# A change to a kernel

A Trainium2 kernel in Tile for eight cores. Each change is traced through the code before it is run; then its result is given, and at the end why.

## The inputs

From the reference program:

~~~python
kernel_name = 'mk_seq_postln_d1_jaxref_r8_1ee1c7'
~~~

The reference program's inputs, by name, type and shape, before any split over the cores:

~~~text
L0_attn_x: bfloat16 [16, 256, 128]
L0_attn_Wq: bfloat16 [128, 128]
L0_attn_Wk: bfloat16 [128, 128]
L0_attn_Wv: bfloat16 [128, 128]
L0_attn_Wo: bfloat16 [128, 128]
L0_attn_bo: bfloat16 [128]
L0_ffn_ln1_g: bfloat16 [128]
L0_ffn_ln1_b: bfloat16 [128]
L0_ffn_ln2_g: bfloat16 [128]
L0_ffn_ln2_b: bfloat16 [128]
L0_ffn_wq: bfloat16 [128, 128]
L0_ffn_bq: bfloat16 [128]
L0_ffn_wk: bfloat16 [128, 128]
L0_ffn_bk: bfloat16 [128]
L0_ffn_wv: bfloat16 [128, 128]
L0_ffn_bv: bfloat16 [128]
L0_ffn_wo: bfloat16 [128, 128]
L0_ffn_bo: bfloat16 [128]
L0_ffn_gate_w: bfloat16 [128, 8]
L0_ffn_gate_b: bfloat16 [8]
L0_ffn_w1: bfloat16 [8, 128, 512]
L0_ffn_b1: bfloat16 [8, 512]
L0_ffn_w2: bfloat16 [8, 512, 128]
L0_ffn_b2: bfloat16 [8, 128]
~~~

## The kernel

This version passes the check below.

~~~python
import contextlib
import numpy as np
from concourse import mybir
BF = mybir.dt.bfloat16
FH = mybir.dt.float16
F32 = mybir.dt.float32
ACTF = mybir.ActivationFunctionType
ALU = mybir.AluOpType
AX = mybir.AxisListType
P = 128
EPS = 1e-5
SCALE = 8.0 ** -0.5
SHIFT = -32.0
BIG = 1e30
def input_shard_spec():
    return {"L0_attn_x": (("core_a", "core_b", "hbm"), None, None)}
def kernel(tc, ins, outs):
    nc = tc.nc
    a = lambda n: ins["L0_attn_" + n]
    f = lambda n: ins["L0_ffn_" + n]
    out = outs[0]
    with contextlib.ExitStack() as st:
        const = st.enter_context(tc.sbuf_pool(name="const", bufs=1))
        work = st.enter_context(tc.sbuf_pool(name="work", bufs=2))
        ppool = st.enter_context(tc.sbuf_pool(name="ppool", bufs=12))
        midp = st.enter_context(tc.sbuf_pool(name="midp", bufs=4))
        psS = st.enter_context(tc.psum_pool(name="psS", bufs=3))
        psO = st.enter_context(tc.psum_pool(name="psO", bufs=2))
        psG = st.enter_context(tc.psum_pool(name="psG", bufs=3))
        ctab = np.zeros((P, 12), np.float32)
        for p in range(P):
            ctab[p, (p // 8) % 4] = 1.0
        ctab[:, 4:12] = 8.0 - np.arange(8)
        ctab_d = nc.inline_tensor(ctab)
        identb = const.tile([P, P], BF, name="identb")
        identh = const.tile([P, P], FH, name="identh")
        for t in (identb, identh):
            nc.gpsimd.memset(t[:], 0.0)
            nc.gpsimd.affine_select(
                out=t[:], in_=t[:], compare_op=ALU.not_equal, fill=1.0, base=0, pattern=[[-1, P]], channel_multiplier=1
            )
        MASK_PE = (0,1,2,3,4,5,6,7)
        maskneg = const.tile([P, P], BF, name="maskneg")
        nc.gpsimd.memset(maskneg[:], 0.0)
        nc.gpsimd.affine_select(
            out=maskneg[:],
            in_=maskneg[:],
            compare_op=ALU.is_ge,
            fill=-BIG,
            base=0,
            pattern=[[1, P]],
            channel_multiplier=-1,
        )
        wz = const.tile([P, 512], BF, name="wz")
        nc.vector.memset(wz[:].bitcast(F32), 0.0)
        KTq = []
        for b in range(2):
            t = const.tile([P, 4, 256], FH, name=f"KTq{b}")
            nc.vector.memset(t[:].rearrange("p j k -> p (j k)").bitcast(F32), 0.0)
            KTq.append(t)
        x_sb = const.tile([P, 4, P], BF, name="x_sb")
        xv = a("x").rearrange("b (c p) d -> p b c d", p=P)
        nc.sync.dma_start(out=x_sb[:, 0:2, :], in_=xv[:, 0])
        W = {}
        ct = const.tile([P, 12], F32, name="ct")
        for nm, eng in (("Wq", nc.sync), ("Wk", nc.scalar), (None, nc.sync), ("Wv", nc.scalar)):
            if nm is None:
                eng.dma_start(out=ct[:], in_=ctab_d[:, :])
                continue
            W[nm] = const.tile([P, P], BF, name="W_" + nm)
            eng.dma_start(out=W[nm][:], in_=a(nm)[:, :])
        hm, ew = ct[:, 0:4], ct[:, 4:12]
        nc.sync.dma_start(out=x_sb[:, 2:4, :], in_=xv[:, 1])
        W["Wo"] = const.tile([P, P], BF, name="W_Wo")
        nc.sync.dma_start(out=W["Wo"][:], in_=a("Wo")[:, :])
        def row_bc(src, n, name, eng):
            t = const.tile([P, n], BF, name=name)
            eng.dma_start(out=t[:], in_=src.rearrange("(o n) -> o n", o=1).broadcast_to([P, n]))
            return t
        bo_bc = row_bc(a("bo"), P, "bo_bc", nc.sync)
        col = {}
        def ld_col(nm):
            col[nm] = const.tile([P, 1], BF, name="c_" + nm)
            nc.sync.dma_start(out=col[nm][:], in_=f(nm).rearrange("(p o) -> p o", o=1))
        ld_col("ln1_g")
        ld_col("ln1_b")
        for nm in ("wk", "wq", "wv", "wo"):
            W[nm] = const.tile([P, P], BF, name="W_" + nm)
            nc.sync.dma_start(out=W[nm][:], in_=f(nm)[:, :])
            if nm == "wk":
                ld_col("bk")
            if nm == "wq":
                ld_col("bq")
        bv_bc = row_bc(f("bv"), P, "bv_bc", nc.sync)
        bof_bc = row_bc(f("bo"), P, "bof_bc", nc.sync)
        ld_col("ln2_g")
        ld_col("ln2_b")
        gb_bc = row_bc(f("gate_b"), 8, "gb_bc", nc.sync)
        gw = const.tile([P, 8], BF, name="gw")
        nc.sync.dma_start(out=gw[:], in_=f("gate_w")[:, :])
        w1 = const.tile([P, 8, 512], BF, name="w1")
        w2 = const.tile([P, 8, 4, P], BF, name="w2")
        b2 = const.tile([8, P], BF, name="b2")
        V = {}
        for L in range(2):
            for b in range(2):
                V[L, b] = const.tile([P, 2, 16, 9], FH, name=f"V{L}{b}")
                nc.gpsimd.memset(V[L, b][:, :, :, 8:9], 1.0)
        ones = const.tile([P, P], BF, name="ones")
        nc.gpsimd.memset(ones[:], 1.0 / P)
        mhalf = const.tile([P, 4], F32, name="mhalf")
        nc.gpsimd.memset(mhalf[:], -0.5)
        nc.sync.dma_start(out=b2[:], in_=f("b2")[:, :])
        b1r = const.tile([32, P], BF, name="b1r")
        nc.sync.dma_start(out=b1r[:], in_=f("b1").rearrange("e (c f) -> (e c) f", f=P))
        for q in range(4):
            nc.sync.dma_start(out=w1[:, 2 * q : 2 * q + 2], in_=f("w1")[2 * q : 2 * q + 2].rearrange("e h f -> h e f"))
            nc.sync.dma_start(
                out=w2[:, 2 * q : 2 * q + 2], in_=f("w2")[2 * q : 2 * q + 2].rearrange("e (c f) h -> f e c h", f=P)
            )
        ohp = []
        for u in range(4):
            t = const.tile([P, P], BF, name=f"ohp{u}")
            nc.gpsimd.memset(t[:], 0.0)
            ohp.append(t)
        def mm(o, l, r, start=True, stop=True):
            nc.tensor.matmul(o, l, r, start=start, stop=stop, skip_group_check=True)
        def transposed(src, ident, dt, n):
            ps = psG.tile([P, n, P], dt, name="tp", tag="G")
            for t in range(n):
                nc.tensor.transpose(ps[:, t, :], src[:, t, :], ident[:])
            return ps[:].rearrange("p t q -> p (t q)")
        quad = [slice(32 * j, 32 * j + 32) for j in range(4)]
        QK = {}
        def qkv0(b, hT):
            QT = work.tile([P, 256], FH, name="QT", tag="QT")
            QTm = work.tile([P, 4, 256], FH, name="QTm", tag="QTm")
            pq = psG.tile([P, 256], F32, name="q", tag="G")
            mm(pq[:], W["Wq"][:], hT[:])
            pk = psG.tile([P, 256], F32, name="k", tag="G")
            mm(pk[:], W["Wk"][:], hT[:])
            nc.vector.tensor_copy(QT[:], pq[:])
            if b == 0:
                for j in range(4):
                    nc.scalar.activation(KTq[b][quad[j], j], pk[quad[j]], ACTF.Copy)
                for i in range(4):
                    nc.vector.tensor_scalar(QTm[:, i], QT[:], hm[:, i : i + 1], None, ALU.mult)
            else:
                KT = work.tile([P, 256], FH, name="KT", tag="KT")
                nc.vector.tensor_copy(KT[:], pk[:])
                nc.vector.tensor_copy(KTq[b][quad[0], 0], KT[quad[0]])
                for i in range(4):
                    nc.vector.tensor_scalar(QTm[:, i], QT[:], hm[:, i : i + 1], None, ALU.mult)
                for j in range(1, 4):
                    nc.vector.tensor_copy(KTq[b][quad[j], j], KT[quad[j]])
            QK[0, b] = (QTm, KTq[b])
            yield
            pv = psG.tile([P, 2, P], F32, name="vps", tag="G")
            for t in range(2):
                mm(pv[:, t], hT[:, t * P : (t + 1) * P], W["Wv"][:])
            nc.vector.tensor_copy(V[0, b][:, :, :, 0:8], pv[:].rearrange("p t (h d) -> p t h d", d=8))
            yield
        def qkv1(b, t, hT):
            if t == 0:
                QK[1, b] = (work.tile([P, 4, 256], FH, name="QTm1", tag="QTm1"), KTq[b])
            QTm = QK[1, b][0]
            ts = slice(t * P, (t + 1) * P)
            pqk = psG.tile([P, 2, P], F32, name="qk", tag="G")
            mm(pqk[:, 1], W["wk"][:], hT[:, ts])
            mm(pqk[:, 0], W["wq"][:], hT[:, ts])
            KT = work.tile([P, P], FH, name="KT1", tag="KT1")
            nc.vector.tensor_scalar(KT[:], pqk[:, 1], col["bk"][:], None, ALU.add)
            QT = work.tile([P, P], FH, name="QT1", tag="QT1")
            nc.vector.tensor_scalar(QT[:], pqk[:, 0], col["bq"][:], None, ALU.add)
            nc.vector.tensor_copy(KTq[b][quad[0], 0, ts], KT[quad[0]])
            for j in range(1, 4):
                nc.gpsimd.tensor_copy(KTq[b][quad[j], j, ts], KT[quad[j]])
            for i in range(4):
                nc.vector.tensor_scalar(QTm[:, i, ts], QT[:], hm[:, i : i + 1], None, ALU.mult)
            yield
            pv = psG.tile([P, P], F32, name="vps", tag="G")
            mm(pv[:], ones[:], bv_bc[:], stop=False)
            mm(pv[:], hT[:, ts], W["wv"][:], start=False)
            o_ap = V[1, b][:, t, :, 0:8]
            src = pv[:].rearrange("p (h d) -> p h d", d=8)
            if b == 0:
                nc.scalar.activation(o_ap, src, ACTF.Copy)
            else:
                nc.vector.tensor_copy(o_ap, src)
            yield
        recs = const.tile([P, 8, 16], F32, name="recs")
        nrec = [0]
        def normalize(O, nq):
            n0 = nrec[0]
            nrec[0] = (n0 + nq) % 8
            rec = recs[:, n0 : n0 + nq]
            nc.vector.reciprocal(rec, O[:, :, :, 8])
            ctx = work.tile([P, nq, P], FH, name="ctx", tag="ctx")
            for t in range(nq):
                nc.vector.tensor_tensor(
                    ctx[:, t].rearrange("p (h d) -> p h d", d=8),
                    O[:, t, :, 0:8],
                    rec[:, t].unsqueeze(2).broadcast_to([P, 16, 8]),
                    ALU.mult,
                )
            return ctx
        def proj_out(ret, ctx, n, wo, res, bias):
            ps = psG.tile([P, n, P], F32, name="po", tag="G")
            for t in range(n):
                mm(ps[:, t], *res(t), start=(t == 0), stop=False)
                mm(ps[:, t], ones[:], bias[:], start=False, stop=False)
            ctxT = work.tile([P, n * P], FH, name="ctxT", tag="ctxT")
            nc.vector.tensor_copy(ctxT[:], transposed(ctx, identh, FH, n))
            yield
            for t in range(n):
                mm(ps[:, t], ctxT[:, t * P : (t + 1) * P], wo[:], start=False)
            ret.append(ps)
            yield
        def ln_stats(y, n):
            mv = work.tile([P, n, 2], F32, name="mv", tag="mv")
            for t in range(n):
                bn = work.tile([P, 6], F32, name="bn", tag="bn")
                nc.vector.bn_stats(bn[:], y[:, t])
                nc.vector.bn_aggr(mv[:, t], bn[:])
            return mv
        def exps(S, **kw):
            Pt = ppool.tile([P, 4, P], BF, name="Pt", tag="Pt")
            nc.scalar.activation(Pt[:].rearrange("p c q -> p (c q)"), S[:], ACTF.Exp, scale=SCALE, **kw)
            return Pt
        def causal(v, pat):
            nc.gpsimd.affine_select(
                out=v, in_=v, compare_op=ALU.is_ge, fill=0.0, base=0, pattern=pat + [[1, P]], channel_multiplier=-1
            )
        OO, PP = {}, {}
        def S_step(s, part=None):
            L, v = divmod(s, 8) if s < 8 else (1, s - 8)
            u, j = divmod(v, 4)
            b = u if L == 0 else u // 2
            qt = u % 2
            QTm, Kq = QK[L, b]
            tiles = PP.setdefault(s, {})
            if L == 0:
                src = [(kt, q) for kt, q in ((0, 0), (0, 1), (1, 1))]
            else:
                src = [(kt, qt) for kt in range(2)]
            for n, (kt, q) in enumerate(src):
                if part is not None and n != part:
                    continue
                S = psS.tile([P, 512], F32, name="S", tag="S")
                on_pe = L == 0 and kt == q and s in MASK_PE
                if on_pe:
                    mm(S[:], identb[:], maskneg[:].unsqueeze(1).broadcast_to([P, 4, P]), stop=False)
                mm(S[:], Kq[:, j, kt * P : (kt + 1) * P], QTm[:, :, q * P : (q + 1) * P], start=not on_pe)
                if L == 0:
                    Pt = exps(S)
                    if kt == q and not on_pe:
                        causal(Pt[:], [[0, 4]])
                else:
                    Pt = exps(S, bias=SHIFT)
                tiles[n] = Pt
        def warm(rhs=None):
            rhs = wz[:] if rhs is None else rhs
            t = psS.tile([P, 512], F32, name="warm", tag="S")
            n = rhs.shape[-1]
            mm(t[:, 0:n], rhs[:, 0:P], rhs)
        def PV_step(s, part=None):
            L, v = divmod(s, 8) if s < 8 else (1, s - 8)
            u, j = divmod(v, 4)
            b = u if L == 0 else u // 2
            Vt = V[L, b]
            T = PP[s]
            for t in range(2) if L == 0 else range(1):
                if part is not None and t != part:
                    continue
                key = (0, u, t) if L == 0 else (1, u)
                if j == 0:
                    OO[key] = psO.tile([P, 1, 16, 9], F32, name="O", tag="O")
                O = OO[key]
                for i in range(4):
                    h = 4 * j + i
                    if L == 0 and t == 0:
                        mm(O[:, 0, h], T[0][:, i], Vt[:, 0, h])
                    else:
                        lo, hi = (1, 2) if L == 0 else (0, 1)
                        mm(O[:, 0, h], T[lo][:, i], Vt[:, 0, h], stop=False)
                        mm(O[:, 0, h], T[hi][:, i], Vt[:, 1, h], start=False)
        live = {}
        x1s, lows = [None] * 2, {}
        def stage_a(b):
            xT = work.tile([P, 256], BF, name="xT", tag="xT")
            live["x"] = xT[:]
            nc.vector.tensor_copy(xT[:], transposed(x_sb[:, 2 * b : 2 * b + 2], identb, BF, 2))
            yield
            yield from qkv0(b, xT)
        def stage_c(b, t):
            ctx = normalize(OO[0, b, t], 1)
            ret = []
            yield from proj_out(ret, ctx, 1, W["Wo"], lambda _: (identb[:], x_sb[:, 2 * b + t]), bo_bc)
            ps = ret[0]
            if t == 0:
                lows[b] = (
                    work.tile([P, 2, 2], F32, name="mvc", tag="mvc"),
                    work.tile([P, 2], F32, name="q", tag="q"),
                    work.tile([P, 2], F32, name="r", tag="r"),
                    work.tile([P, 2, P], FH, name="xh", tag="xh"),
                    work.tile([P, 256], FH, name="hT", tag="hT"),
                )
            mv, q, r, xh, hT = lows[b]
            bn = work.tile([P, 6], F32, name="bn", tag="bn")
            nc.vector.bn_stats(bn[:], ps[:, 0])
            nc.vector.bn_aggr(mv[:, t], bn[:])
            nc.vector.tensor_scalar(q[:, t : t + 1], mv[:, t, 1:2], 1.0 + EPS, EPS * EPS, ALU.mult, ALU.add)
            nc.gpsimd.tensor_tensor(r[:, t : t + 1], q[:, t : t + 1], mhalf[:, 0:1], ALU.pow)
            nc.vector.tensor_scalar(xh[:, t], ps[:, 0], mv[:, t, 0:1], r[:, t : t + 1], ALU.subtract, ALU.mult)
            ts = slice(t * P, (t + 1) * P)
            nc.vector.tensor_scalar(
                hT[:, ts],
                transposed(xh[:, t : t + 1], identh, FH, 1),
                col["ln1_g"][:],
                col["ln1_b"][:],
                ALU.mult,
                ALU.add,
            )
            live["xh"], live["hT"] = xh[:, t], hT[:, ts]
            yield
            yield from qkv1(b, t, hT)
        def stage_c2(b):
            mv, q, r, xh, _ = lows[b]
            r0 = work.tile([P, 2], F32, name="r0", tag="r0")
            nc.vector.tensor_scalar(r0[:], mv[:, :, 1], EPS, None, ALU.add)
            nc.gpsimd.tensor_tensor(r0[:], r0[:], mhalf[:, 0:2], ALU.pow)
            nc.gpsimd.tensor_tensor(r[:], r[:], q[:], ALU.mult)
            nc.gpsimd.tensor_tensor(r0[:], r0[:], r[:], ALU.mult)
            x1 = const.tile([P, 2, P], FH, name=f"x1_{b}")
            for t in range(2):
                (nc.vector if b == 0 else nc.gpsimd).tensor_scalar(x1[:, t], xh[:, t], r0[:, t : t + 1], None, ALU.mult)
            x1s[b] = x1
        def rstd(mv):
            r = work.tile([P, 1], F32, name="r2", tag="r2")
            nc.vector.tensor_scalar(r[:], mv[:, 0, 1:2], EPS, None, ALU.add)
            nc.gpsimd.tensor_tensor(r[:], r[:], mhalf[:, 0:1], ALU.pow)
            return r
        G = {}
        def stage_e(u):
            b, qt = u // 2, u % 2
            ctx = normalize(OO[1, u], 1)
            ret = []
            yield from proj_out(ret, ctx, 1, W["wo"], lambda t: (identh[:], x1s[b][:, qt]), bof_bc)
            ps = ret[0]
            mv = ln_stats(ps, 1)
            r = rstd(mv)
            xh = work.tile([P, 1, P], FH, name="xh2", tag="xh2")
            nc.vector.tensor_scalar(xh[:, 0], ps[:, 0], mv[:, 0, 0:1], r[:], ALU.subtract, ALU.mult)
            x12 = const.tile([P, P], FH, name=f"x12{u}")
            nc.vector.tensor_tensor(x12[:], ps[:, 0], x1s[b][:, qt], ALU.add)
            hT = const.tile([P, P], FH, name=f"h2T{u}")
            nc.vector.tensor_scalar(
                hT[:], transposed(xh, identh, FH, 1), col["ln2_g"][:], col["ln2_b"][:], ALU.mult, ALU.add
            )
            ohT = const.tile([P, P], BF, name=f"ohT{u}")
            G[u] = (hT, ohp[u], ohT, x12)
            yield
            lg = psG.tile([P, 8], F32, name="lgp", tag="G")
            mm(lg[:], ones[:], gb_bc[:], stop=False)
            mm(lg[:], hT[:], gw[:], start=False)
            mx = work.tile([P, 1], F32, name="mx", tag="mx")
            nc.vector.tensor_reduce(out=mx[:], in_=lg[:], axis=AX.X, op=ALU.max)
            cand = work.tile([P, 8], F32, name="cand", tag="cand")
            nc.vector.scalar_tensor_tensor(cand[:], lg[:], mx[:], ew, ALU.is_ge, ALU.mult)
            mx2 = work.tile([P, 1], F32, name="mx2", tag="mx2")
            nc.vector.tensor_reduce(out=mx2[:], in_=cand[:], axis=AX.X, op=ALU.max)
            nc.vector.tensor_scalar(ohp[u][:, 0:8], cand[:], mx2[:], None, ALU.is_equal)
            yield
            nc.vector.tensor_copy(ohT[:], transposed(ohp[u][:].unsqueeze(1), identb, BF, 1))
            yield
        ON_DVE = {0: (0, 2, 4, 6), 1: (0, 3, 6), 2: (0, 3, 6), 3: (0, 3, 6)}
        b1T = const.tile([P, 8, 4], F32, name="b1T")
        nb1 = const.tile([P, 8, 4], BF, name="nb1")
        b1b = const.tile([P, 8, 4], BF, name="b1b")
        cst = {}
        cstT = {}
        for k in (0, 1):
            cst[k] = const.tile([P, P], FH, name=f"cst{k}")
            nc.gpsimd.memset(cst[k][:], 0.0)
            cstT[k] = const.tile([P, 8], FH, name=f"cstT{k}")
            nc.gpsimd.memset(cstT[k][:], 0.0)
        def b1_consts():
            ps = psG.tile([P, 32], BF, name="b1ps", tag="G")
            nc.tensor.transpose(ps[:], b1r[:], identb[0:32, 0:32])
            nc.vector.tensor_copy(b1T[:].rearrange("p e c -> p (e c)"), ps[:])
            nc.gpsimd.tensor_copy(b1b[:], b1T[:])
            nc.gpsimd.tensor_scalar(nb1[:], b1T[:], -1.0, None, ALU.mult)
        def moe_consts():
            pc = psG.tile([P, 8], F32, name="pc", tag="G")
            for e in range(8):
                for fc in range(4):
                    mm(pc[:, e : e + 1], w2[:, e, fc], b1b[:, e, fc : fc + 1], start=(e + fc == 0), stop=(fc == 3))
            nc.vector.tensor_copy(cstT[0][:, 0:7:2], pc[:, 0:7:2])
            nc.vector.tensor_copy(cstT[1][:, 0:7:3], pc[:, 0:7:3])
            yield
            for k in (0, 1):
                pt = psG.tile([8, P], FH, name="pt", tag="G")
                nc.tensor.transpose(pt[:], cstT[k][:], identh[:])
                nc.vector.tensor_tensor(cst[k][0:8], pt[:], b2[:], ALU.add)
            yield
        yms = {}
        mids, Ys = {}, {}
        def Z_step(k):
            u, e = divmod(k, 8)
            hT = G[u][0]
            z = psS.tile([P, 512], F32, name="z", tag="S")[:].rearrange("p (c t) -> p c t", c=4)
            for fc in range(4):
                mm(z[:, fc], w1[:, e, fc * P : (fc + 1) * P], hT[:], start=(fc == 0))
            mid = midp.tile([P, 4, P], BF, name="mid", tag="mid")
            if e in ON_DVE[u]:
                nc.vector.tensor_tensor(mid[:], z, nb1[:, e].unsqueeze(2).broadcast_to([P, 4, P]), ALU.max)
            else:
                for fc in range(4):
                    nc.scalar.activation(mid[:, fc], z[:, fc], ACTF.Relu, bias=b1T[:, e, fc : fc + 1])
            mids[k] = mid
        def D_step(k):
            u, e = divmod(k, 8)
            if e == 0:
                yms[u] = work.tile([P, 8, P], FH, name="ym", tag="ym")
            if e % 4 == 0:
                Ys[u] = psO.tile([P, 4, P], F32, name="Y", tag="O")
            Y, mid = Ys[u], mids.pop(k)
            for fc in range(4):
                mm(Y[:, e % 4], mid[:, fc], w2[:, e, fc], start=(e % 4 == 0 and fc == 0), stop=(fc == 3))
            if e % 4 == 3:
                g = e // 4
                oh = G[u][1]
                nc.vector.tensor_tensor(
                    yms[u][:, 4 * g : 4 * g + 4], Y[:], oh[:, 4 * g : 4 * g + 4].unsqueeze(2).broadcast_to([P, 4, P]), ALU.mult
                )
        def moe_out(u, hT, oh, ohT, x12, o):
            ym = yms[u]
            fin = psG.tile([P, P], F32, name="fin", tag="G")
            mm(fin[:], identh[:], x12[:], stop=False)
            mm(fin[:], ohT[:], cst[0 if u == 0 else 1][:], start=False, stop=False)
            for e in range(8):
                mm(fin[:], identh[:], ym[:, e], start=False, stop=(e == 7))
            mv = ln_stats(fin[:].unsqueeze(1), 1)
            r = rstd(mv)
            nc.vector.tensor_scalar(o, fin[:], mv[:, 0, 0:1], r[:], ALU.subtract, ALU.mult)
        o_tiles = []
        for u in range(4):
            o_tiles.append(const.tile([P, 1, P + 2 if u == 1 else P], BF, name=f"o_{u}"))
        okc = o_tiles[1][:, 0, P : P + 1]
        nc.gpsimd.memset(o_tiles[1][:, 0, P:], 1.0)
        def safe_check():
            clip = work.tile([P, P], F32, name="clip", tag="clip")
            rv = recs[:].rearrange("p t h -> p (t h)")
            nc.gpsimd.tensor_scalar(clip[:], rv, 1.0 / BIG, BIG, ALU.max, ALU.min)
            ok = work.tile([P, P], BF, name="ok", tag="ok")
            nc.vector.tensor_tensor(ok[:], clip[:], rv, ALU.is_equal)
            nc.vector.tensor_reduce(out=okc, in_=ok[:], axis=AX.X, op=ALU.min)
        gens = {"a0": stage_a(0), "a1": stage_a(1), **{f"c{b}{t}": stage_c(b, t) for b in range(2) for t in range(2)}}
        for u in range(4):
            gens[f"e{u}"] = stage_e(u)
        gens["mc"] = moe_consts()
        def run(prog):
            for tok in prog.split():
                if tok in gens:
                    next(gens[tok])
                elif tok[0] == "S":
                    n = tok[1:].rstrip("abc")
                    for part in tok[1 + len(n) :] or [None]:
                        S_step(int(n), part and "abc".index(part))
                elif tok[0] == "W":
                    n, _, k = tok[1:].partition(".")
                    for _ in range(int(n)):
                        warm(live[k] if k else None)
                elif tok[0] == "P":
                    n = tok[1:].rstrip("ab")
                    PV_step(int(n), "ab".index(tok[-1]) if len(n) < len(tok) - 1 else None)
                elif tok[0] == "Z":
                    Z_step(int(tok[1:]))
                elif tok[0] == "D":
                    D_step(int(tok[1:]))
                elif tok[0] == "f":
                    u = int(tok[1:])
                    moe_out(u, *G[u], o_tiles[u][:, 0, 0:P])
                elif tok == "x0" or tok == "x1":
                    stage_c2(int(tok[1]))
                elif tok == "ck":
                    safe_check()
                elif tok == "b1c":
                    b1_consts()
                elif tok == "c32":
                    for nm in ("bk", "bq"):
                        t = const.tile([P, 1], F32, name="c32_" + nm)
                        nc.gpsimd.tensor_copy(t[:], col[nm][:])
                        col[nm + "32"] = t
                else:
                    raise ValueError(tok)
        with tc.manual_schedule(engines={mybir.EngineType.PE}):
            run("W4 a0 a0 W2.x S0a S1a a0 a1 S2a P0a S3a P1a a1")
        run("c32 S0b S0c P2a S1b S1c P3a S2b P0b c00 S2c a1 S3b P1b S3c c00 P2b S4a S4b P3b c00 c01 S4c S5a c00 S5b c01 S5c c00 P4a S6a P4b c01")
        run("S6b P5a S6c P5b c01 S7a P6a S7b P6b c01 S7c S8a S9a P7a S10a P7b S11a")
        run("c10 S8b c10 S9b c11 P8 S10b c10 P9 c11 S11b c10 P10 c11 S12 P11 c10 c11 S13 P12 c11 b1c x0")
        run("S14 P13 e0 e0 S15 P14 S16 x1 P15 e0 e0 S17 P16 e1 e1 e0")
        run("S18 P17 Z0 S19 Z1 D0 P18 e1 e1 S20 Z2 D1 P19 e2 e2 e1 S21 Z3 D2 P20 mc mc S22 Z4 D3 P21")
        run("S23 Z5 D4 P22 e2 e2 P23 Z6 D5 e3 e3 e2 Z7 D6 Z8 D7 Z9 D8 Z10 D9 e3 e3 Z11 D10 Z12 D11 e3 Z13 D12")
        run("Z14 D13 Z15 D14 Z16 D15 f0 Z17 ck D16 Z18 D17 f1")
        run("Z19 D18 Z20 D19 Z21 D20 Z22 D21 Z23 D22 Z24 D23 Z25 D24 Z26 D25 f2")
        run("Z27 D26 Z28 D27 Z29 D28 Z30 D29 Z31 D30 D31 f3")
        def exact_attention(L, b):
            QTm, Kq = QK[L, b]
            Vt = V[L, b]
            Os = []
            for qt in range(2):
                O = psO.tile([P, 1, 16, 9], F32, name="Ox", tag="O")
                Os.append(O)
                for h in range(16):
                    j, i = divmod(h, 4)
                    S = psS.tile([P, 512], F32, name="S", tag="S")
                    mm(S[:, 0:256], QTm[:, i, qt * P : (qt + 1) * P], Kq[:, j, :])
                    sb = work.tile([P, 256], F32, name="sb", tag="sb")
                    nc.vector.tensor_copy(sb[:], S[:, 0:256])
                    if L == 0:
                        nc.gpsimd.affine_select(
                            out=sb[:],
                            in_=sb[:],
                            compare_op=ALU.is_ge,
                            fill=-BIG,
                            base=qt * P,
                            pattern=[[-1, 256]],
                            channel_multiplier=1,
                        )
                    m = work.tile([P, 1], F32, name="rm", tag="rm")
                    nc.vector.tensor_reduce(out=m[:], in_=sb[:], axis=AX.X, op=ALU.max)
                    nb = work.tile([P, 1], F32, name="nb", tag="nb")
                    nc.vector.tensor_scalar(nb[:], m[:], -SCALE, None, ALU.mult)
                    pe = work.tile([P, 2, P], BF, name="pe", tag="pe")
                    nc.scalar.activation(
                        pe[:].rearrange("p c k -> p (c k)"), sb[:], ACTF.Exp, scale=SCALE, bias=nb[:]
                    )
                    pT = work.tile([P, 256], BF, name="pT", tag="pT")
                    nc.vector.tensor_copy(pT[:], transposed(pe, identb, BF, 2))
                    o = O[:, 0, h]
                    mm(o, pT[:, 0:P], Vt[:, 0, h], stop=False)
                    mm(o, pT[:, P : 2 * P], Vt[:, 1, h], start=False)
            return Os
        ov = out.rearrange("(r b) (c p) d -> b c p r d", b=2, p=P)
        def gather(tiles, nm):
            ev = [const.tile([P, 8, t.shape[-1]], BF, name=f"{nm}{u}") for u, t in enumerate(tiles)]
            with tc.collective(replica_groups=[list(range(8))], shared_outs=[e[:] for e in ev], sems=4) as cc:
                for u in range(4):
                    cc.remote_dma_broadcast_einops(
                        ev[u][:], tiles[u][:, 0], remote_sem=cc.sems[u], repeat="R p f -> S p R f"
                    )
                for u in range(4):
                    cc.wait_inc(cc.sems[u], 16, acquire=[ev[u][:]])
            for u in range(4):
                nc.sync.dma_start(out=ov[u // 2, u % 2], in_=ev[u][:, :, 0:P])
            return ev
        ev = gather(o_tiles, "ev")
        pf = psG.tile([1, 8], F32, name="pf", tag="G")
        mm(pf[:], ones[:, 0:1], ev[1][:, :, P])
        mn = work.tile([1, 1], F32, name="mn", tag="mn")
        nc.vector.tensor_reduce(out=mn[:], in_=pf[:], axis=AX.X, op=ALU.min)
        flag = work.tile([1, 1], mybir.dt.int32, name="flag", tag="flag")
        nc.vector.tensor_scalar(flag[:], mn[:], 1.0, None, ALU.not_equal)
        unsafe = nc.values_load(flag[:], min_val=0, max_val=1)
        with tc.If(unsafe > 0, preferred_fallthrough_block=False):
            xo = [const.tile([P, 1, P], BF, name=f"xo_{u}") for u in range(4)]
            for b in range(2):
                for _ in stage_a(b):
                    pass
                Os = exact_attention(0, b)
                for t in range(2):
                    OO[0, b, t] = Os[t]
                    for _ in stage_c(b, t):
                        pass
                stage_c2(b)
                Os = exact_attention(1, b)
                for qt in range(2):
                    OO[1, 2 * b + qt] = Os[qt]
                    for _ in stage_e(2 * b + qt):
                        pass
            for u in range(4):
                for k in range(8 * u, 8 * u + 8):
                    Z_step(k)
                    D_step(k)
                moe_out(u, *G[u], xo[u][:, 0])
            gather(xo, "xev")
~~~

## The check

Each version is built for the chip and then run in the instruction-level simulator with its race detector on. The run must end, and the outputs must be finite and agree with the reference within bounds. A version can fail by a data race, a semaphore race, a deadlock, NaN or inf, wrong values, a read of memory that it has not written, or a refusal by the build. The simulator fills memory that was never written with NaN and refuses most reads of bytes that still belong to an earlier tile. Tile gives a tile its slot at its first write; tiles of one tag take their slots in the order in which the code first writes them, while other ready work may be reordered; a deadlock over slots is found when the kernel is built.

## Change 1, to the kernel above

~~~diff
--- before.py
+++ after.py
@@ -497,11 +497,10 @@
         with tc.manual_schedule(engines={mybir.EngineType.PE}):
             run("W4 a0 a0 W2.x S0a S1a a0 a1 S2a P0a S3a P1a a1")
         run("c32 S0b S0c P2a S1b S1c P3a S2b P0b c00 S2c a1 S3b P1b S3c c00 P2b S4a S4b P3b c00 c01 S4c S5a c00 S5b c01 S5c c00 P4a S6a P4b c01")
-        run("S6b P5a S6c P5b c01 S7a P6a S7b P6b c01 S7c S8a S9a P7a S10a P7b S11a")
-        run("c10 S8b c10 S9b c11 P8 S10b c10 P9 c11 S11b c10 P10 c11 S12 P11 c10 c11 S13 P12 c11 b1c x0")
-        run("S14 P13 e0 e0 S15 P14 S16 x1 P15 e0 e0 S17 P16 e1 e1 e0")
-        run("S18 P17 Z0 S19 Z1 D0 P18 e1 e1 S20 Z2 D1 P19 e2 e2 e1 S21 Z3 D2 P20 mc mc S22 Z4 D3 P21")
-        run("S23 Z5 D4 P22 e2 e2 P23 Z6 D5 e3 e3 e2 Z7 D6 Z8 D7 Z9 D8 Z10 D9 e3 e3 Z11 D10 Z12 D11 e3 Z13 D12")
+        run("S6b P5a S6c P5b c01 S7a P6a S7b P6b c01 S7c S8a P7a S9a P7b c10 S10a c11 S11a")
+        run("c10 S8b c11 S9b c10 P8 S10b c11 P9 c10 S11b c11 P10 c10 x0 S12 c11 P11 e0 S13 e0 P12 b1c S14 P13 e0 S15 P14 x1 e0 S16 P15 e0")
+        run("S17 e1 P16 e1 e1 Z0 S18 e1 P17 e1 Z1 D0 S19")
+        run("P18 Z2 D1 S20 Z3 D2 e2 P19 S21 e2 Z4 D3 P20 S22 Z5 D4 mc mc P21 S23 e2 e2 Z6 D5 P22 e2 Z7 D6 P23 Z8 D7 e3 e3 Z9 D8 e3 e3 Z10 D9 e3 Z11 D10 Z12 D11 Z13 D12")
         run("Z14 D13 Z15 D14 Z16 D15 f0 Z17 ck D16 Z18 D17 f1")
         run("Z19 D18 Z20 D19 Z21 D20 Z22 D21 Z23 D22 Z24 D23 Z25 D24 Z26 D25 f2")
         run("Z27 D26 Z28 D27 Z29 D28 Z30 D29 Z31 D30 D31 f3")
~~~

### Trace

1. The diff, in order. Only the token strings passed to `run` change.
   - Line 3: `P7a S9a P7b` move earlier, and the first `c10` and `c11` move in (psO tag "O", psG tag "G", tag "ctx").
   - Line 4: c10 and c11 alternate, `x0` moves earlier, e0 starts after P11, and `b1c`, `x1` and S12..S16 move.
   - Lines 5 and 6: e1, e2, e3, Z, D, S and P17..P23 are interleaved anew (psS "S", psO "O", psG "G", midp "mid").

   No shape, operand or pool changes.

2. Do the generators get the right number of `next` calls? stage_c yields twice in `proj_out`, once itself and twice in qkv1, so 5.
   - c01 gets 3 calls from the unchanged line plus 2.
   - c10 and c11 each get 1 in line 3 and 4 in line 4.
   - stage_e yields 2 + 3 = 5. e0 has five in line 4, e1 five in line 5, and e2 and e3 five each in line 6.
   - mc has two.

   No StopIteration arises.

3. Is every S, P, Z and D present once? S12..S16 are in line 4, S17..S19 in line 5 and S20..S23 in line 6. P8..P15, P16, P17 and P18..P23 follow the same way. Z0..Z13 and D0..D12 are complete, and the next line begins with `Z14 D13`. Each D follows its Z, and at most two or three mids live against bufs=4. Nothing is lost.

4. Do c10 and c11 start too early? c10 calls `normalize(OO[0, b, t], 1)` on O(0,1,0), written by P4a..P7a; P7a comes before it. c11 needs P4b..P7b, and P7b also comes before it. K overwrites of KTq[1] come at the fourth c10 call, after S7c. These are in order.

5. Can psG (bufs=3) lock up, since po of c10 and po of c11 are live together? Two po plus one transient make three. The second calls add no tile, and the third c10 call needs one transient before its po has finished. With slots taken from whichever is free, the third slot serves. No cycle is shown by the printed lines.

6. Is x1s set before use? `x0` precedes the first e0, and stage_c2(0) uses lows[0] after c01 ended. `x1` follows the last c11 and precedes e2. `b1c` precedes Z0, and G[0] is set by the third e0, also before Z0. All closed.

7. Which P steps feed each stage_e? In PV_step, `L, v = divmod(s, 8) if s < 8 else (1, s - 8)` and `u, j = divmod(v, 4)`. So u=0 is P8..P11, u=1 is P12..P15, u=2 is P16..P19 and u=3 is P20..P23.
   - e0: `c11 P11 e0`, after P11.
   - e1: `P15 e0` and then `S17 e1`, after P15.
   - e2: `Z3 D2 e2 P19 S21 e2`. The first e2 stands before P19.
   - e3: after `P23 Z8 D7`.

8. What does that first e2 read? stage_e(2) runs `ctx = normalize(OO[1, u], 1)`, which does `nc.vector.reciprocal(rec, O[:, :, :, 8])` over all 16 heads, and then multiplies `O[:, t, :, 0:8]`. By then P16 wrote heads 0..3, P17 heads 4..7 and P18 heads 8..11. Heads 12..15 (bytes 432..575 of the 576 in each partition) are written only by P19, which is s=19: v=11, u=2, j=3.

9. Could the read be ordered behind P19? Dependencies follow the order in which instructions are traced. The reciprocal is traced before P19's matmuls, so P19 becomes a later write that waits for the read. PE is under `manual_schedule`, so P19 also stays behind e2's matmuls there. No line delays the read.

10. What lies in those bytes? psO has two slots, and the O tiles come in order (1,0), (1,1), (1,2). P16's tile takes the slot given up by (1,0), whose bytes 432..575 were written by P11. For tile (1,2) they are unwritten and still belong to the earlier tile. The Trainium skill's PSUM page says `first_mm` clears bits and not data, so P16's `start` flag does not initialise them.

11. Does anything else meet a fault earlier? D0's Y replaces O(1,1), released by e1's first call, which is earlier. P20 replaces O(1,2), released after e2 and P19, both earlier. D4 follows D3. No slot cycle appears.

12. Weighing. The e2 read before P19 is certain on every schedule, and it reads bytes of an earlier tile. A slot cycle in psG from the two live po tiles is only a remote possibility. The forecast is a refused read of unwritten or stale PSUM in the first e2.

Verdict before the run: it reads memory that it has not written, or goes out of bounds (chance of passing: 3 in 100).

### Result

The version read memory that it had not written, or went out of bounds.

~~~text
concourse.bass_interp.WorkerFailure: Worker process crashed during simulation: 1 (exit code 1), 2 (exit code 1), 3 (exit code 1), 4 (exit code 1), 5 (exit code 1), 6 (exit code 1), 7 (exit code 1), 8 (exit code 1)
Worker 1 raised RuntimeError: Attempt to read data for psum tensor O_897 (id: 93) accessed memory that's potentially conflicting with
- O_656 (line 277, id: 64)
(The other workers' errors are in this exception's `raised`, and on stderr.)
~~~

## Trying a fix

Steps 8 to 10 found this fault. In the message, `O_897` is likely the tile of P16..P19 and `O_656` the earlier holder of its slot, that of P8..P11. A repair must trace P19 before the first e2; the other stage_e starts already follow their last P step.

~~~diff
--- before.py
+++ after.py
@@ -501,5 +501,5 @@
         run("c10 S8b c11 S9b c10 P8 S10b c11 P9 c10 S11b c11 P10 c10 x0 S12 c11 P11 e0 S13 e0 P12 b1c S14 P13 e0 S15 P14 x1 e0 S16 P15 e0")
         run("S17 e1 P16 e1 e1 Z0 S18 e1 P17 e1 Z1 D0 S19")
-        run("P18 Z2 D1 S20 Z3 D2 e2 P19 S21 e2 Z4 D3 P20 S22 Z5 D4 mc mc P21 S23 e2 e2 Z6 D5 P22 e2 Z7 D6 P23 Z8 D7 e3 e3 Z9 D8 e3 e3 Z10 D9 e3 Z11 D10 Z12 D11 Z13 D12")
+        run("P18 Z2 D1 S20 Z3 D2 P19 e2 S21 e2 Z4 D3 P20 S22 Z5 D4 mc mc P21 S23 e2 e2 Z6 D5 P22 e2 Z7 D6 P23 Z8 D7 e3 e3 Z9 D8 e3 e3 Z10 D9 e3 Z11 D10 Z12 D11 Z13 D12")
         run("Z14 D13 Z15 D14 Z16 D15 f0 Z17 ck D16 Z18 D17 f1")
         run("Z19 D18 Z20 D19 Z21 D20 Z22 D21 Z23 D22 Z24 D23 Z25 D24 Z26 D25 f2")
~~~

With P19 first, all 16 heads of `OO[1, 2]` are written before `normalize` reads them. The psO order stays (1,2), Y of D0, (1,3), Y of D4, and each slot is given up earlier in the token order. In psG, e2's po and the `mc` transients need at most three slots. At most four `Pt` tiles are live there, against 12. The remaining risk is a fault elsewhere in the new interleaving that the stopped run hid. Chance of passing: 91 in 100.

The patched version passed the check.

The run confirms the order `P19 e2` and that this check finds no second fault in the patched version, which was not run on a chip. The patch cures the fault. It gives up only the first e2 call's place ahead of P19; the rest of the change stays. The code shows no other place to mend, since e0, e1 and e3 start after P11, P15 and P23. Since moving P19 was enough, `O_897` is the tile of P16..P19; which earlier tile `O_656` is remains inferred.

## Why change 1 failed

The rule comes from the check: most reads of bytes that still belong to an earlier tile are refused, this one among them. Tile's own dependencies hold a read behind writes traced before it, not behind writes traced after it. Before the change, `P19 e2 e2` traced the last four heads first.

A chip would be harmed: the PSUM page says clearing bits keeps the data, so unit 2 would normalize an earlier tile's heads 12 to 15 without an error (not run).

The trace in hindsight. Steps 7 and 8 decided it, and both hold. Step 9 is false where it says "PE is under `manual_schedule`": only `run("W4 ...")` is indented under that `with`, so the changed strings lie outside it. The order there rests on the read being traced before P19's writes, which suffices.

Step 1 is false on one token of line 3: only P7a and P7b move earlier, while S9a now stands after P7a. Step 10's "takes the slot given up by (1,0)" is a likely guess, because e1's release of (1,1) is also traced before P16. The slots that step 11 names rest on the same guess.

Step 5 is false where it says that the third c10 call needs a transient before its po has finished: `xh` is the last read of that po, it is traced before the transpose, and the transpose reads `xh`. The patched version settles the psG doubt of step 5 for this check.

To carry over. When a schedule string of tokens is reordered, list for each consumer every producer token that fills the bytes it reads, and check that the last of them stands before the call that reads them.
